# A change to a kernel

A Trainium2 kernel in raw Bass. Each change is traced through the code before it is run; then its result is given, and at the end why.

## The inputs

From the reference program:

~~~python
kernel_name = 'mk_prb_d1_jaxref_r4_b26716'
_drawn_inputs = setup_inputs
def setup_inputs(seed: int=0):
    np.random.seed(seed)
    _w = jnp.asarray
    def _L0_attn_setup():
        import jax, jax.numpy as jnp
        import numpy as np
        import math
        D_MODEL = 512
        NUM_HEADS = 16
        HEAD_DIM = D_MODEL // NUM_HEADS
        key = jax.random.key(seed)
        k_x, k_wqkv, k_bqkv, k_wo, k_bo = jax.random.split(key, 5)
        B, S = (2, 512)
        scale = 1.0 / math.sqrt(D_MODEL)
        return {'x': jax.random.normal(k_x, (B, S, D_MODEL), dtype=jnp.float32), 'w_qkv': jax.random.normal(k_wqkv, (3 * D_MODEL, D_MODEL), dtype=jnp.float32) * scale, 'b_qkv': jax.random.normal(k_bqkv, (3 * D_MODEL,), dtype=jnp.float32) * 0.01, 'w_out': jax.random.normal(k_wo, (D_MODEL, D_MODEL), dtype=jnp.float32) * scale, 'b_out': jax.random.normal(k_bo, (D_MODEL,), dtype=jnp.float32) * 0.01}
    _L0_attn_in = _L0_attn_setup()
    def _L0_ffn_setup():
        import jax, jax.numpy as jnp
        import numpy as np
        HIDDEN = 512
        INTER = 1408
        B, S = (2, 512)
        def _ternary(key, shape):
            return jax.random.randint(key, shape, -1, 2).astype(jnp.float32)
        key = jax.random.key(seed)
        ks = jax.random.split(key, 7)
        x = jax.random.normal(ks[0], (B, S, HIDDEN), dtype=jnp.float32)
        gate_w = _ternary(ks[1], (INTER, HIDDEN))
        up_w = _ternary(ks[2], (INTER, HIDDEN))
        down_w = _ternary(ks[3], (HIDDEN, INTER))
        gate_s = jax.random.uniform(ks[4], (INTER,), minval=0.01, maxval=0.1, dtype=jnp.float32)
        up_s = jax.random.uniform(ks[5], (INTER,), minval=0.01, maxval=0.1, dtype=jnp.float32)
        down_s = jax.random.uniform(ks[6], (HIDDEN,), minval=0.01, maxval=0.1, dtype=jnp.float32)
        return {'x': x, 'gate_w': gate_w, 'up_w': up_w, 'down_w': down_w, 'gate_s': gate_s, 'up_s': up_s, 'down_s': down_s}
    _L0_ffn_in = _L0_ffn_setup()
    _d = {'L0_attn_x': _L0_attn_in['x'], 'L0_attn_w_qkv': _L0_attn_in['w_qkv'], 'L0_attn_b_qkv': _L0_attn_in['b_qkv'], 'L0_attn_w_out': _L0_attn_in['w_out'], 'L0_attn_b_out': _L0_attn_in['b_out'], 'L0_ffn_gate_w': _L0_ffn_in['gate_w'], 'L0_ffn_up_w': _L0_ffn_in['up_w'], 'L0_ffn_down_w': _L0_ffn_in['down_w'], 'L0_ffn_gate_s': _L0_ffn_in['gate_s'], 'L0_ffn_up_s': _L0_ffn_in['up_s'], 'L0_ffn_down_s': _L0_ffn_in['down_s']}
    _x0 = _d['L0_attn_x']
    _d['L0_attn_x'] = jax.random.normal(jax.random.fold_in(jax.random.key(seed), 1), (16, 512, 512), dtype=_x0.dtype)
    del _x0
    return _d
def setup_inputs(seed=0):
    import zlib
    import numpy as np
    out = dict(_drawn_inputs(seed))
    spreads = {}
    factors = {'L0_attn_b_qkv': 8.0, 'L0_attn_b_out': 8.0}
    for name, (base, spread) in spreads.items():
        noise = np.random.default_rng([zlib.crc32(name.encode()), seed]).standard_normal(out[name].shape)
        drawn = base * np.exp(spread * noise) if base else spread * noise
        out[name] = jnp.asarray(drawn.astype(out[name].dtype))
    for name, factor in factors.items():
        out[name] = (out[name] * factor).astype(out[name].dtype)
    return out
~~~

## The kernel

This version passes the check below. Parts that the changes do not touch are left out, as marked.

~~~python
from contextlib import ExitStack
import math
import concourse.bass as bass
from concourse import mybir
F32 = mybir.dt.float32
F16 = mybir.dt.float16
I32 = mybir.dt.int32
ALU = mybir.AluOpType
ACT = mybir.ActivationFunctionType
AX = mybir.AxisListType.X
ABSMAX = bass.bass_isa.ReduceOp.absmax
P = 128
B, S, D = 16, 512, 512
H, HD = 16, 32
FF = 1408
EPS = 1e-5
DC = D // P
TT = S // P
NT = FF // P
QK = 2 * D // P
E3 = 3 * D
HG = P // HD
KQ = 3 * HD
MROWS = 2
KS_ROWS = KQ + MROWS
MSCALE = 1024.0
BIGHALF = 32768.0
OW = 66
HSHIFT = 2.0 ** -7
PW = 1280
POFF = [0, 512, 1024, 896]
AOFF = [(4, 0), (2, 256), (4, 128), (3, 0)]
PARTS = dict(v=3, q=3, k=3, g=2, u=2)
QK_BEFORE = {0: 1, 2: 2, 4: 3}
ITEMS = [("v", 2), ("v", 3)]
# ... lines 36 to 39 left out
STEPS = range(-1, H + 1)
PLACES = {-1: (3, 3, 2)} | {s: (2, 1, 1) for s in range(H - 1)}
def lay_out():
    parts = [(n, k) for n, (kind, _) in enumerate(ITEMS) for k in range(PARTS[kind])]
    placed, ends = {}, {}
    for step, counts in PLACES.items():
# ... lines 46 to 52 left out
PLACED, ENDS = lay_out()
def qk_count(kind, t):
    return 2 * t + (kind == "k") + 1
STACK_DMAS = 6
PER = dict(
# ... lines 58 to 70 left out
LN_SEMS = {"ln_stats", "ln_moments", "ln_vareps", "ln_norm", "ln_hi", "ln_lo", "ln_rstd", "x_loaded",
           "x_turned", "x_t_done"}
QKV, GATE, UP, OUT, DOWN = range(5)
WIDTHS = [E3, FF, FF, D, D]
CHUNKS = [DC, DC, DC, DC, NT]
WB = 512
BLOCKS = [c * w // WB for c, w in zip(CHUNKS, WIDTHS)]
FIRST_BLOCK = [sum(BLOCKS[:i]) for i in range(5)]
GROUP, LAG = 2, 4
GROUPS = [[(FIRST_BLOCK[i] + j, min(GROUP, BLOCKS[i] - j)) for j in range(0, BLOCKS[i], GROUP)]
          for i in range(5)]
MAX_COL = {QKV: 0, "hidden": 1, GATE: 2, UP: 3, OUT: 4, DOWN: 5, "bias": 6}
def groups_until(i):
    return sum(len(g) for g in GROUPS[:i + 1])
def at(b, name, n):
    return b * PER[name] + n
def block_program(nc, x, w_qkv_t, b_qkv, w_out_t, b_out, gate_t, up_t, down_t, gate_s, up_s, down_s, out):
    with ExitStack() as ctx:
        def sb(name, shape, dt=F32):
            return ctx.enter_context(nc.sbuf_tensor(name, shape, dt))
        x_t = sb("x_t", [P, DC, 2, S], F16)
        n_stack, n_v, n_p, n_h, n_o = H * S, TT * H * OW, 8 * PW, 2 * NT * S, 2 * TT * D
        n_weights = 2 * WB * sum(BLOCKS)
        memory = sb("memory", [P, n_weights + 2 * n_stack + n_v + n_p + n_h + n_o], F16)
        stage = sb("stage", [P, 2, 2, 2, S], F16)
# ... lines 96 to 99 left out
        ident = sb("ident", [P, P], F16)
        big_ident = sb("big_ident", [P, P], F16)
        future = sb("future", [P, P], F16)
        bqk = sb("bqk", [P, QK])
        gs = sb("gs", [P, NT])
        us = sb("us", [P, NT])
        tanh_scale = sb("tanh_scale", [P, NT])
        h_scale = sb("h_scale", [P, NT])
        amax = sb("amax", [P, 8])
        amax_all = sb("amax_all", [P, 8])
        two = sb("two", [P, 8])
        inv = sb("inv", [P, 8])
        cst = sb("cst", [P, 8])
        lo_block = sb("lo_block", [P, BLOCKS[GATE] + BLOCKS[UP]])
        lo_max = sb("lo_max", [P, 2])
        lo_flag = sb("lo_flag", [P, 2])
        stats = sb("stats", [P, TT, 6])
        moments = sb("moments", [P, TT, 2])
        vareps = sb("vareps", [P, TT])
# ... lines 119 to 125 left out
        ps = ctx.enter_context(nc.psum_tensor("ps", [P, 8, 512], F32))
# ... lines 127 to 133 left out
        def area(offset, n):
            return memory[:, offset:offset + n]
# ... lines 136 to 149 left out
        x_hl = area(o_p + 2 * TT * D, 2 * TT * D).rearrange("p (w t n) -> p w t n", w=2, t=TT)
        def h_t(w, f, toks=slice(0, S)):
            return h_all[:, NT - 1 - f, w, toks]
        def part_of(w, first_block, n):
            return area(2 * WB * first_block, 2 * WB * n).rearrange("p (j w n) -> p j w n", w=2, n=WB)[:, :, w, :]
        def float32_of(first_block, n):
            return area(2 * WB * (first_block + LAG), 2 * WB * n).bitcast(F32)
        def weight(i, w, chunk, cols):
            at_col = chunk * WIDTHS[i] + cols.start
            block, col = FIRST_BLOCK[i] + at_col // WB, at_col % WB
            n = cols.stop - cols.start
            assert col + n <= WB
            return memory[:, 2 * WB * block + WB * w + col:2 * WB * block + WB * w + col + n]
        sources = [w_qkv_t, gate_t, up_t, w_out_t, down_t]
        sem = {n: ctx.enter_context(nc.semaphore(n)) for n in PER}
        weights_loaded = [ctx.enter_context(nc.semaphore(f"weights_loaded{i}")) for i in range(5)]
        smalls_loaded = ctx.enter_context(nc.semaphore("smalls_loaded"))
        max_found = ctx.enter_context(nc.semaphore("max_found"))
        batch_ready = ctx.enter_context(nc.semaphore("batch_ready"))
        max_reduced = ctx.enter_context(nc.semaphore("max_reduced"))
        scaling = ctx.enter_context(nc.semaphore("scaling"))
        qkv_scaled = ctx.enter_context(nc.semaphore("qkv_scaled"))
        ffn_in_scaled = ctx.enter_context(nc.semaphore("ffn_in_scaled"))
        outs_scaled = ctx.enter_context(nc.semaphore("outs_scaled"))
        w_hi_done = ctx.enter_context(nc.semaphore("w_hi_done"))
        w_lo_done = ctx.enter_context(nc.semaphore("w_lo_done"))
        lo_found = ctx.enter_context(nc.semaphore("lo_found"))
        flags_done = ctx.enter_context(nc.semaphore("flags_done"))
        consts_done = ctx.enter_context(nc.semaphore("consts_done"))
        wait_over = {e: ctx.enter_context(nc.semaphore(f"wait_over_{e}")) for e in ("dve", "pool", "sp")}
        block = ctx.enter_context(nc.Block())
        N_CONSTS = 8
        N_QKV_SCALED = 7
        N_FFN_IN_SCALED = 4
        FFN_SPLIT_STEP = 0
        OUTS_STEP = 2
        POOL_A, POOL_B, POOL_C = 1, 4, 9
        OUTS_SPLIT = {4: (OUT, range(2)), 5: (DOWN, range(0, 2)), 6: (DOWN, range(2, 4)), 7: (DOWN, range(4, 6))}
        @block.sync
        def _(sp):
            sp.dma_start(x_in, x[0].rearrange("(t p) n -> p t n", p=P)).then_inc(sem["x_loaded"], 16)
            def load(i):
                sp.dma_start(float32_of(FIRST_BLOCK[i], BLOCKS[i]).rearrange("p (c n) -> p c n", c=CHUNKS[i]),
                             sources[i].rearrange("(c p) n -> p c n", p=P)).then_inc(weights_loaded[i], 16)
            load(QKV)
            for dst, src in [
                (bqk[:, :], b_qkv[0:2 * D].rearrange("(t p) -> p t", p=P)),
                (bv_bc[:, :], b_qkv[2 * D:E3].partition_broadcast(P)),
                (gs[:, :], gate_s.rearrange("(t p) -> p t", p=P)),
                (us[:, :], up_s.rearrange("(t p) -> p t", p=P)),
                (bout_bc[:, :], b_out.partition_broadcast(P)),
                (downs_bc[:, :], down_s.partition_broadcast(P)),
            ]:
                sp.dma_start(dst, src, allow_slow_non_contiguous=True).then_inc(smalls_loaded, 16)
            for i in (GATE, UP, OUT, DOWN):
                load(i)
            def row(b, last):
                for t in range(DC):
                    for j in range(HG):
                        name = f"stacked{j}"
                        if t:
                            sp.wait_ge(sem[name], at(b, name, 16 * STACK_DMAS * t)).then_inc(wait_over["sp"], 1)
                        for side, dst in enumerate([qs, ks]):
                            if j == 0:
                                sp.wait_ge(sem["qk_lo"], at(b, "qk_lo", 2 * t + side + 1))\
                                  .then_inc(wait_over["sp"], 1)
                            for g in range(3):
                                part = [(0, 0, 1), (0, 1, 0)][side][g]
                                sp.dma_start(dst[g * HD:(g + 1) * HD, t * HG + j, :],
                                             stage[j * HD:(j + 1) * HD, t % 2, side, part, :])\
                                  .then_inc(sem[name], 16)
                sp.wait_ge(sem["pv_ready"], at(b, "pv_ready", H))
                if not last:
                    sp.dma_start(x_in, x[b + 1].rearrange("(t p) n -> p t n", p=P)).then_inc(sem["x_loaded"], 16)
                for t in range(TT):
                    sp.dma_start(res[:, t, :], x[b].rearrange("(t p) n -> p t n", p=P)[:, t, :])\
                      .then_inc(sem["res_loaded"], 16)
                for t in range(TT):
                    sp.wait_ge(sem["out_added"], at(b, "out_added", t + 1))
                    sp.dma_start(out[b].rearrange("(t p) n -> p t n", p=P)[:, t, :], res[:, t, :])\
                      .then_inc(sem["out_stored"], 16)
            row(0, False)
            with sp.Fori(1, B - 1) as b:
                row(b, False)
            row(B - 1, True)
            sp.wait_ge(sem["out_stored"], B * PER["out_stored"])
        @block.tensor
        def _(pe):
            def mm(o, l, r, start, stop):
                return nc.tensor.matmul(o, lhsT=l, rhs=r, start=start, stop=stop, skip_group_check=True)
# ... lines 240 to 251 left out
            turn_x(0)
            pe.wait_ge(w_lo_done, groups_until(QKV))
            has_lo = {}
            def ffn_weights_ready():
                pe.wait_ge(w_lo_done, groups_until(UP))
                pe.wait_ge(flags_done, 1)
                has_lo["gate, up"] = pe.value_load(lo_flag[0:1, 0:1].bitcast(I32))
            def out_weights_ready():
                pe.wait_ge(w_lo_done, groups_until(DOWN))
                pe.wait_ge(flags_done, 2)
                has_lo["down"] = pe.value_load(lo_flag[0:1, 1:2].bitcast(I32))
            def row(b, first, last_row):
                def qk_part(bank, kind, t, k):
                    a, v = [(0, 0), (1, 0), (0, 1)][k]
                    col = (t + (DC if kind == "k" else 0)) * P
                    for c in range(DC):
                        last = mm(ps[:, bank, :], weight(QKV, a, c, slice(col, col + P)), x_t[:, c, v, :],
                                  k == 0 and c == 0, k == 2 and c == DC - 1)
                    if k == 2:
                        last.then_inc(sem["qk_ready"], 1)
                def v_part(bank, t, k):
                    a, v = [(0, 0), (1, 0), (0, 1)][k]
                    for c in range(DC):
                        last = mm(ps[:, bank, :], x_t[:, c, v, t * P:(t + 1) * P], weight(QKV, a, c, slice(2 * D, E3)),
                                  k == 0 and c == 0, k == 2 and c == DC - 1)
                    if k == 2:
                        last.then_inc(sem["v_ready"], 1)
# ... lines 279 to 347 left out
                def max_rows(s):
                    pe.wait_ge(sem["max_lo"], at(b, "max_lo", s + 1))
                    for qt in range(TT):
                        last = mm(ps[0:MROWS, 3, qt * P:(qt + 1) * P], max_hl[:, qt, :], ident[:, :], True, True)
                    last.then_inc(sem["max_rows_ready"], 1)
                def scores(s):
                    pe.wait_ge(sem["max_stored"], at(b, "max_stored", s + 1))
                    for kt in (0, 1, 3, 2):
                        w = S - kt * P
                        last = mm(ps_flat[:, POFF[kt]:POFF[kt] + w], ks[0:KS_ROWS, s, kt * P:(kt + 1) * P],
                                  qs[0:KS_ROWS, s, kt * P:S], True, True)
                    last.then_inc(sem["scores_ready"], 1)
                def values(s):
                    h = s
                    if s == 0:
                        pe.wait_ge(sem["v_lo"], at(b, "v_lo", TT))
                        pe.wait_ge(sem["ones_set"], at(b, "ones_set", 1))
                    else:
                        pe.wait_ge(sem["o_sum"], at(b, "o_sum", s))
# ... lines 367 to 442 left out
        def _(act):
            def split_hi(i, groups):
                for n in groups:
                    done = groups_until(i - 1) + n
                    if done >= 2:
                        act.wait_ge(w_lo_done, done - 1)
                    block, count = GROUPS[i][n]
                    nc.scalar.activation(part_of(0, block, count),
                                         float32_of(block, count).rearrange("p (j n) -> p j n", n=WB), ACT.Copy,
                                         scale=inv[:, MAX_COL[i]:MAX_COL[i] + 1]).then_inc(w_hi_done, 1)
            act.wait_ge(qkv_scaled, 1)
            split_hi(QKV, range(len(GROUPS[QKV])))
            def keep_x(b, first):
                if not first:
                    act.wait_ge(sem["up_ready"], at(b - 1, "up_ready", NT))
                for c in range(DC):
                    act.wait_ge(sem["x_turned"], at(b, "x_turned", c + 1))
                    nc.scalar.copy(x_t[:, c, :, :].rearrange("p w n -> p (w n)"),
                                   ps[:, 4 + c, :].bitcast(F16)).then_inc(sem["x_t_done"], 1)
            keep_x(0, True)
            act.wait_ge(qkv_scaled, N_QKV_SCALED)
            def row(b, first, last_row):
                def qk_hi(bank, kind, t):
                    n = qk_count(kind, t)
                    act.wait_ge(sem["qk_ready"], at(b, "qk_ready", n))
                    tile = t + (DC if kind == "k" else 0)
                    nc.scalar.activation(stage[:, t % 2, int(kind == "k"), 0, :], ps[:, bank, :], ACT.Identity,
                                         bias=bqk[:, tile:tile + 1]).then_inc(sem["qk_hi"], 1)
                def v_hi(t):
                    act.wait_ge(sem["v_biased"], at(b, "v_biased", t + 1))
                    if t == 0 and not (isinstance(b, int) and b == 0):
                        act.wait_ge(sem["out_stored"], at(b - 1, "out_stored", 16 * TT))
                    nc.scalar.copy(vv[:, t, :, 0:HD], hidden_tmp[:, t % 2, :].rearrange("p (h d) -> p h d", h=H))\
                        .then_inc(sem["v_hi"], 1)
                def tanh(bank, f):
                    act.wait_ge(sem["gate_ready"], at(b, "gate_ready", f + 1))
                    if f < 2:
                        act.wait_ge(sem["v_lo"], at(b, "v_lo", TT - 1 + f))
                    else:
                        act.wait_ge(sem["h_lo"], at(b, "h_lo", f - 1))
                    nc.scalar.activation(hidden_tmp[:, f % 2, :], ps[:, bank, :], ACT.Tanh,
                                         scale=tanh_scale[:, f:f + 1]).then_inc(sem["tanh_done"], 1)
                def h_hi(f):
                    act.wait_ge(sem["hidden"], at(b, "hidden", f + 1))
                    nc.scalar.copy(h_t(0, f), hidden_tmp[:, f % 2, :]).then_inc(sem["h_hi"], 1)
                def first_read(step, place):
                    for n in ENDS.get((step, place), []):
                        kind, i = ITEMS[n]
                        if kind in "qk":
                            qk_hi(6 + n % 2, kind, i)
                        elif kind == "g":
                            tanh(6 + n % 2, i)
                def second_read(step, place):
                    for n in ENDS.get((step, place), []):
                        kind, i = ITEMS[n]
                        if kind == "v":
                            v_hi(i)
                        elif kind == "u":
                            h_hi(i)
# ... lines 502 to 505 left out
                for step in STEPS:
                    nxt, val = step + 1, step - 1
                    first_read(step - 1, 2)
                    if 0 <= step < H:
                        act.wait_ge(sem["masked"], at(b, "masked", step + 1))
                        if step >= 2:
                            act.wait_ge(sem["pv_ready"], at(b, "pv_ready", step - 1))
                        nc.scalar.copy(ph[step % 2], p32[step % 2]).then_inc(sem["p_hi"], 1)
                    if 0 <= val:
                        act.wait_ge(sem["pv_ready"], at(b, "pv_ready", val + 1))
                        if val:
                            act.wait_ge(sem["o_sum"], at(b, "o_sum", val))
                        nc.scalar.copy(o_lo_sb[:, :, :], ps[:, 5, 0:TT * OW].rearrange(
                            "p (t w) -> p t w", t=TT)[:, :, HD + 2:OW]).then_inc(sem["o_lo_part"], 1)
                    if nxt < H:
                        act.wait_ge(sem["max_rows_ready"], at(b, "max_rows_ready", nxt + 1))
                        nc.scalar.copy(qs[KQ:KS_ROWS, nxt, :], ps[0:MROWS, 3, :]).then_inc(sem["max_stored"], 1)
                    first_read(step, 0)
                    second_read(step - 1, 2)
                    second_read(step, 0)
                    first_read(step, 1)
                    if nxt < H:
                        act.wait_ge(sem["scores_ready"], at(b, "scores_ready", nxt + 1))
                        if nxt >= 2:
                            act.wait_ge(sem["p_lo"], at(b, "p_lo", nxt - 1))
                        nc.scalar.activation(p32[nxt % 2], ps_flat[:, 0:PW], ACT.Exp,
                                             scale=cst[:, 0:1]).then_inc(sem["exp_done"], 1)
                    second_read(step, 1)
                    if first and step == FFN_SPLIT_STEP:
                        act.wait_ge(ffn_in_scaled, 3)
                        split_hi(GATE, range(len(GROUPS[GATE])))
                        split_hi(UP, range(len(GROUPS[UP])))
                        act.wait_ge(ffn_in_scaled, N_FFN_IN_SCALED)
                    if first and step in OUTS_SPLIT:
                        if step == min(OUTS_SPLIT):
                            act.wait_ge(outs_scaled, 3)
                        split_hi(*OUTS_SPLIT[step])
                for c in range(DC):
                    act.wait_ge(sem["attn_turned"], at(b, "attn_turned", c + 1))
                    if c == 0:
                        act.wait_ge(sem["scores_ready"], at(b, "scores_ready", H))
                    nc.scalar.copy(o_t[:, c, :, :].rearrange("p w n -> p (w n)"),
                                   ps[:, 4 + c, :].bitcast(F16)).then_inc(sem["attn_t_done"], 1)
                if not last_row:
                    keep_x(b + 1, False)
            row(0, True, False)
            with act.Fori(1, B - 1) as b:
                row(b, False, False)
            row(B - 1, False, True)
        @block.vector
        def _(dve):
            v = nc.vector
            def reduce_max(i):
                dve.wait_ge(weights_loaded[i], 16)
                v.tensor_reduce(amax[:, MAX_COL[i]:MAX_COL[i] + 1], float32_of(FIRST_BLOCK[i], BLOCKS[i]), AX,
                                ALU.max, apply_absolute_value=True)\
                    .then_inc(max_found if i == QKV else batch_ready, 1)
            def power_of_two(cols, count, done):
                v.tensor_scalar(amax_all[:, cols], amax_all[:, cols], 2.0 ** -60, None, ALU.max).then_inc(scaling, 1)
                dve.wait_ge(scaling, count + 1)
                v.tensor_scalar(two[:, cols].bitcast(I32), amax_all[:, cols].bitcast(I32), 0x7F800000, None,
                                ALU.bitwise_and).then_inc(scaling, 1)
                dve.wait_ge(scaling, count + 2)
                v.reciprocal(inv[:, cols], two[:, cols]).then_inc(done, 3)
                dve.wait_ge(done, 3)
            def split_lo(i, groups):
                for n in groups:
                    dve.wait_ge(w_hi_done, groups_until(i - 1) + n + 1)
                    block, count = GROUPS[i][n]
                    v.scalar_tensor_tensor(out=part_of(1, block, count),
                                           in0=float32_of(block, count).rearrange("p (j n) -> p j n", n=WB),
                                           scalar=inv[:, MAX_COL[i]:MAX_COL[i] + 1], in1=part_of(0, block, count),
                                           op0=ALU.mult, op1=ALU.subtract).then_inc(w_lo_done, 1)
            def find_lo(col, first_block, n, count):
                v.tensor_reduce(lo_block[:, 0:n], part_of(1, first_block, n).bitcast(I32), AX, ALU.max,
                                apply_absolute_value=True).then_inc(lo_found, 1)
                dve.wait_ge(lo_found, count + 1)
                v.tensor_reduce(lo_max[:, col:col + 1], lo_block[:, 0:n], AX, ALU.max,
                                apply_absolute_value=True).then_inc(lo_found, 1)
            def prepare_qkv():
                dve.wait_ge(smalls_loaded, 16 * 6)
                hid, bias = MAX_COL["hidden"], MAX_COL["bias"]
                v.tensor_tensor(h_scale[:, :], gs[:, :], us[:, :], ALU.mult).then_inc(max_found, 1)
                v.tensor_reduce(amax[:, bias:bias + 1], bqk[:, :], AX, ALU.max, apply_absolute_value=True)\
                    .then_inc(max_found, 1)
                v.tensor_reduce(amax[:, bias + 1:bias + 2], bv_bc[:, :], AX, ALU.max, apply_absolute_value=True)\
                    .then_inc(max_found, 1)
                dve.wait_ge(max_found, 1)
                v.tensor_reduce(amax[:, hid:hid + 1], h_scale[:, :], AX, ALU.max, apply_absolute_value=True)\
                    .then_inc(max_found, 1)
                reduce_max(QKV)
                dve.wait_ge(max_found, 5)
                v.tensor_tensor(amax[:, 0:1], amax[:, 0:1], amax[:, bias:bias + 1], ALU.max).then_inc(max_found, 1)
                dve.wait_ge(max_found, 6)
                v.tensor_tensor(amax[:, 0:1], amax[:, 0:1], amax[:, bias + 1:bias + 2], ALU.max)\
                    .then_inc(batch_ready, 1)
                dve.wait_ge(max_reduced, 1)
                power_of_two(slice(0, 2), 0, qkv_scaled)
                split_lo(QKV, range(len(GROUPS[QKV])))
                v.tensor_scalar(bqk[:, :], bqk[:, :], inv[:, 0:1], None, ALU.mult).then_inc(qkv_scaled, 1)
                v.tensor_scalar(bv_bc[:, :], bv_bc[:, :], inv[:, 0:1], None, ALU.mult).then_inc(qkv_scaled, 1)
                v.tensor_scalar(h_scale[:, :], h_scale[:, :], inv[:, hid:hid + 1], HSHIFT, ALU.mult, ALU.mult)\
                    .then_inc(qkv_scaled, 1)
                v.tensor_scalar(cst[:, 0:1], two[:, 0:1], two[:, 0:1], 1.0 / math.sqrt(HD), ALU.mult, ALU.mult)\
                    .then_inc(qkv_scaled, 1)
                dve.wait_ge(qkv_scaled, N_QKV_SCALED)
            def prepare_ffn_in():
                dve.wait_ge(max_reduced, 2)
                power_of_two(slice(2, 4), 2, ffn_in_scaled)
                v.tensor_scalar(tanh_scale[:, :], gs[:, :], two[:, 2:3], 0.5, ALU.mult, ALU.mult)\
                    .then_inc(ffn_in_scaled, 1)
                split_lo(GATE, range(len(GROUPS[GATE])))
                split_lo(UP, range(len(GROUPS[UP])))
                dve.wait_ge(w_lo_done, groups_until(UP))
                find_lo(0, FIRST_BLOCK[GATE], BLOCKS[GATE] + BLOCKS[UP], 0)
            def scale_outs():
                dve.wait_ge(max_reduced, 3)
                power_of_two(slice(4, 6), 4, outs_scaled)
                v.tensor_tensor(cst[:, 1:2], two[:, 0:1], two[:, 4:5], ALU.mult).then_inc(outs_scaled, 1)
                v.tensor_scalar(cst[:, 2:3], two[:, 1:2], two[:, 2:3], 0.5 / HSHIFT, ALU.mult, ALU.mult)\
                    .then_inc(outs_scaled, 1)
                dve.wait_ge(outs_scaled, 5)
                v.tensor_scalar(cst[:, 2:3], cst[:, 2:3], two[:, 3:4], two[:, 5:6], ALU.mult, ALU.mult)\
                    .then_inc(outs_scaled, 1)
                dve.wait_ge(outs_scaled, 6)
            def layernorm(b, first):
                dve.wait_ge(sem["x_loaded"], at(b, "x_loaded", 16))
                for t in range(TT):
                    v.bn_stats(stats[:, t, :], x_in[:, t, :]).then_inc(sem["ln_stats"], 1)
                for t in range(TT):
                    dve.wait_ge(sem["ln_stats"], at(b, "ln_stats", t + 1)).then_inc(wait_over["dve"], 1)
                    v.bn_aggr(moments[:, t, :], stats[:, t, :]).then_inc(sem["ln_moments"], 1)
                dve.wait_ge(sem["ln_moments"], at(b, "ln_moments", TT))
                v.tensor_scalar(vareps[:, :], moments[:, :, 1], EPS, None, ALU.add).then_inc(sem["ln_vareps"], 1)
            def normalise(b, t):
                dve.wait_ge(sem["ln_rstd"], at(b, "ln_rstd", 1))
                v.tensor_scalar(x_in[:, t, :], x_in[:, t, :], moments[:, t, 0:1], rstd[:, t:t + 1],
                                ALU.subtract, ALU.mult).then_inc(sem["ln_norm"], 1)
                dve.wait_ge(sem["ln_norm"], at(b, "ln_norm", t + 1))
                v.tensor_copy(x_hl[:, 0, t, :], x_in[:, t, :]).then_inc(sem["ln_hi"], 1)
                dve.wait_ge(sem["ln_hi"], at(b, "ln_hi", t + 1))
                v.tensor_tensor(x_hl[:, 1, t, :], x_in[:, t, :], x_hl[:, 0, t, :], ALU.subtract)\
                    .then_inc(sem["ln_lo"], 1)
            layernorm(0, True)
            for t in range(TT):
                normalise(0, t)
            prepare_qkv()
            def row(b, first, last_row):
                def qk_lo(bank, kind, t):
                    n = qk_count(kind, t)
                    dve.wait_ge(sem["qk_hi"], at(b, "qk_hi", n))
                    tile = t + (DC if kind == "k" else 0)
                    v.scalar_tensor_tensor(out=stage[:, t % 2, int(kind == "k"), 1, :], in0=ps[:, bank, :],
                                           scalar=bqk[:, tile:tile + 1],
                                           in1=stage[:, t % 2, int(kind == "k"), 0, :],
                                           op0=ALU.add, op1=ALU.subtract).then_inc(sem["qk_lo"], 1)
                def v_bias(bank, t):
                    dve.wait_ge(sem["v_ready"], at(b, "v_ready", t + 1))
                    if t >= 2:
                        dve.wait_ge(sem["v_lo"], at(b, "v_lo", t - 1))
                    v.tensor_tensor(hidden_tmp[:, t % 2, :], ps[:, bank, :], bv_bc[:, :], ALU.add)\
                        .then_inc(sem["v_biased"], 1)
                def v_lo(t):
                    dve.wait_ge(sem["v_hi"], at(b, "v_hi", t + 1))
                    v.tensor_tensor(vv[:, t, :, HD + 2:OW],
                                    hidden_tmp[:, t % 2, :].rearrange("p (h d) -> p h d", h=H),
                                    vv[:, t, :, 0:HD], ALU.subtract).then_inc(sem["v_lo"], 1)
                def gated(bank, f):
                    dve.wait_ge(sem["tanh_done"], at(b, "tanh_done", f + 1))
                    v.scalar_tensor_tensor(out=hidden_tmp[:, f % 2, :], in0=hidden_tmp[:, f % 2, :], scalar=1.0,
                                           in1=ps[:, bank, :], op0=ALU.add, op1=ALU.mult).then_inc(sem["gated"], 1)
                def hidden(bank, f):
                    dve.wait_ge(sem["gated"], at(b, "gated", f + 1))
                    dve.wait_ge(sem["up_ready"], at(b, "up_ready", f + 1))
                    v.scalar_tensor_tensor(out=hidden_tmp[:, f % 2, :], in0=hidden_tmp[:, f % 2, :],
                                           scalar=h_scale[:, f:f + 1], in1=ps[:, bank, :], op0=ALU.mult,
                                           op1=ALU.mult).then_inc(sem["hidden"], 1)
                def h_lo(f):
                    dve.wait_ge(sem["h_hi"], at(b, "h_hi", f + 1))
                    v.tensor_tensor(h_t(1, f), hidden_tmp[:, f % 2, :], h_t(0, f), ALU.subtract)\
                        .then_inc(sem["h_lo"], 1)
                def first_read(step, place):
                    for n in ENDS.get((step, place), []):
                        kind, i = ITEMS[n]
                        bank = 6 + n % 2
                        if kind == "v":
                            v_bias(bank, i)
                        elif kind in "qk":
                            qk_lo(bank, kind, i)
                        elif kind == "g":
                            gated(bank, i)
                        else:
                            hidden(bank, i)
                def second_read(step, place):
                    for n in ENDS.get((step, place), []):
                        kind, i = ITEMS[n]
                        if kind == "v":
                            v_lo(i)
                        elif kind == "u":
                            h_lo(i)
                def row_max(s):
                    for n, qts in enumerate([(3,), (0, 2), (1,)]):
                        dve.wait_ge(sem["max_scores_ready"], at(b, "max_scores_ready", 3 * s + n + 1))
                        for qt in qts:
                            bank, col = AOFF[qt]
                            v.tensor_reduce(minus_max[:, qt:qt + 1], ps[:, bank, col:col + (qt + 1) * P], AX,
                                            ALU.max, negate=True).then_inc(sem["block_max"], 1)
                    dve.wait_ge(sem["block_max"], at(b, "block_max", 4 * s + 4))
                    v.tensor_scalar(max_hl[:, :, 0], minus_max[:, :], 1.0 / MSCALE, None, ALU.mult)\
                        .then_inc(sem["max_hi"], 1)
                    dve.wait_ge(sem["max_hi"], at(b, "max_hi", s + 1))
                    v.scalar_tensor_tensor(out=max_hl[:, :, 1], in0=minus_max[:, :], scalar=1.0 / MSCALE,
                                           in1=max_hl[:, :, 0], op0=ALU.mult, op1=ALU.subtract)\
                        .then_inc(sem["max_lo"], 1)
                def attention_out(h):
                    o_ps = ps[:, 5, 0:TT * OW].rearrange("p (t w) -> p t w", t=TT)
                    cols = slice(h * HD, (h + 1) * HD)
                    dve.wait_ge(sem["o_lo_part"], at(b, "o_lo_part", h + 1))
                    v.reciprocal(l_recip[:, :], o_ps[:, :, HD]).then_inc(sem["o_recip"], 1)
# ... lines 725 to 728 left out
                                    l_recip[:, :].unsqueeze(2).to_broadcast([P, TT, HD]), ALU.mult)\
                        .then_inc(sem["o_norm"], 1)
                    dve.wait_ge(sem["o_norm"], at(b, "o_norm", h + 1))
                    v.tensor_copy(o_hl[:, 0, :, cols], o_tmp[:, :, :]).then_inc(sem["o_hi"], 1)
                    dve.wait_ge(sem["o_hi"], at(b, "o_hi", h + 1))
                    v.tensor_tensor(o_hl[:, 1, :, cols], o_tmp[:, :, :], o_hl[:, 0, :, cols], ALU.subtract)\
                        .then_inc(sem["o_lo"], 1)
                    dve.wait_ge(sem["o_lo"], at(b, "o_lo", h + 1))
                qk_lo(0, "q", 0)
                qk_lo(1, "k", 0)
                if first:
                    reduce_max(GATE)
                for t in range(2):
                    v_bias(4 + t, t)
                for t in range(2):
                    v_lo(t)
                for step in STEPS[:-2]:
                    nxt, val = step + 1, step - 1
                    row_max(nxt)
                    first_read(step - 1, 2)
                    second_read(step - 1, 1)
                    if 0 <= val:
                        attention_out(val)
                    first_read(step, 0)
                    second_read(step - 1, 2)
                    first_read(step, 1)
                    second_read(step, 0)
                    if first and step == -1:
                        reduce_max(UP)
                    if first and step == FFN_SPLIT_STEP:
                        prepare_ffn_in()
                    if first and step == OUTS_STEP:
                        reduce_max(OUT)
                    if first and step == OUTS_STEP + 1:
                        reduce_max(DOWN)
                    if first and step in OUTS_SPLIT:
                        if step == min(OUTS_SPLIT):
                            scale_outs()
                        split_lo(*OUTS_SPLIT[step])
                        if step == max(OUTS_SPLIT):
                            dve.wait_ge(w_lo_done, groups_until(DOWN))
                            find_lo(1, FIRST_BLOCK[DOWN], BLOCKS[DOWN], 2)
                first_read(H - 2, 2)
                second_read(H - 2, 1)
                second_read(H - 2, 2)
                attention_out(H - 2)
                def combine(t):
                    dve.wait_ge(sem["proj_ready"], at(b, "proj_ready", t + 1))
                    v.scalar_tensor_tensor(out=ffn_out[:, t, :], in0=ps[:, t, :], scalar=cst[:, 1:2],
                                           in1=ffn_out[:, t, :], op0=ALU.mult, op1=ALU.add)\
                        .then_inc(sem["both_added"], 1)
                    dve.wait_ge(sem["both_added"], at(b, "both_added", t + 1))
                    dve.wait_ge(sem["x_plus_bias"], at(b, "x_plus_bias", t + 1))
                    v.tensor_tensor(res[:, t, :], res[:, t, :], ffn_out[:, t, :], ALU.add)\
                        .then_inc(sem["out_added"], 1)
                for t in range(TT):
                    if t == 3 and not last_row:
                        for i in range(TT):
                            normalise(b + 1, i)
# ... lines 788 to 793 left out
                    if t == 0:
                        attention_out(H - 1)
                    if t == 2 and not last_row:
                        layernorm(b + 1, False)
                for t in range(TT):
                    if t == 0:
                        dve.wait_ge(sem["ffn_scaled"], at(b, "ffn_scaled", TT))
                    combine(t)
            row(0, True, False)
            with dve.Fori(1, B - 1) as b:
                row(b, False, False)
            row(B - 1, False, True)
        @block.gpsimd
        def _(pool):
# ... lines 808 to 811 left out
            g.memset(minus_half[:, :], -0.5).then_inc(consts_done, 1)
            pool.wait_ge(consts_done, 4)
            g.affine_select(out=ident[:, :], in_=ident[:, :], compare_op=ALU.not_equal, fill=1.0, base=0,
                            pattern=[[-1, P]], channel_multiplier=1).then_inc(consts_done, 1)
            g.affine_select(out=big_ident[:, :], in_=big_ident[:, :], compare_op=ALU.not_equal, fill=BIGHALF,
                            base=0, pattern=[[-1, P]], channel_multiplier=1).then_inc(consts_done, 1)
            g.affine_select(out=future[:, :], in_=future[:, :], compare_op=ALU.is_ge, fill=-BIGHALF,
                            base=0, pattern=[[-1, P]], channel_multiplier=1).then_inc(consts_done, 1)
            def all_max(cols, count):
                pool.wait_ge(batch_ready, count)
                g.partition_all_reduce(amax_all[:, cols], amax[:, cols], P, ABSMAX).then_inc(max_reduced, 1)
                pool.wait_ge(max_reduced, [1, 3, 5].index(count) + 1)
            def all_lo(col, count):
                pool.wait_ge(lo_found, count)
                g.partition_all_reduce(lo_flag[:, col:col + 1], lo_max[:, col:col + 1], P, ABSMAX)\
                    .then_inc(flags_done, 1)
                pool.wait_ge(flags_done, col + 1)
            def rstd_of(b):
                pool.wait_ge(sem["ln_vareps"], at(b, "ln_vareps", 1))
                g.tensor_tensor(rstd[:, :], vareps[:, :], minus_half[:, :], ALU.pow).then_inc(sem["ln_rstd"], 1)
            rstd_of(0)
            pool.wait_ge(consts_done, N_CONSTS - 1)
            pool.wait_ge(sem["ln_rstd"], 1)
            g.memset(ks[KQ:KS_ROWS, :, :], MSCALE).then_inc(consts_done, 1)
            pool.wait_ge(consts_done, N_CONSTS)
            all_max(slice(0, 2), 1)
            def row(b, first, last_row):
                if not (isinstance(b, int) and b == 0):
                    pool.wait_ge(sem["out_stored"], at(b - 1, "out_stored", 16 * TT))
                edge = vv[:, :, :, HD:HD + 2].rearrange("p k h w -> p (k h) w")
                pool.wait_ge(sem["x_t_done"], at(b, "x_t_done", DC)).then_inc(wait_over["pool"], 1)
                g.memset(edge[:, :, 1:2], 0.0)
                g.memset(edge[:, :, 0:1], 1.0).then_inc(sem["ones_set"], 1)
                def p_lo(s):
                    pool.wait_ge(sem["p_hi"], at(b, "p_hi", s + 1))
                    if s >= 2:
                        pool.wait_ge(sem["pv_ready"], at(b, "pv_ready", s - 1))
                    g.tensor_tensor(pl[s % 2], p32[s % 2], ph[s % 2], ALU.subtract).then_inc(sem["p_lo"], 1)
                for s in range(H + 1):
                    if first and s in (POOL_A, POOL_B, POOL_C):
                        pool.wait_ge(sem["masked"], s)
                    if first and s == POOL_A:
                        all_max(slice(2, 4), 3)
                        all_lo(0, 2)
                    if first and s == POOL_B:
                        all_max(slice(4, 6), 5)
                    if first and s == POOL_C:
                        all_lo(1, 4)
                    if s >= 1:
                        p_lo(s - 1)
                    if s < H:
                        pool.wait_ge(sem["exp_done"], at(b, "exp_done", s + 1)).then_inc(wait_over["pool"], 1)
                        blocks = p32_blocks[s % 2]
                        g.affine_select(out=blocks, in_=blocks, compare_op=ALU.is_ge, fill=0.0, base=0,
                                        pattern=[[0, 3], [1, P]], channel_multiplier=-1)
                        part = p32[s % 2][:, POFF[3]:POFF[3] + P]
                        g.affine_select(out=part, in_=part, compare_op=ALU.is_ge, fill=0.0, base=0,
                                        pattern=[[1, P]], channel_multiplier=-1).then_inc(sem["masked"], 1)
                if not last_row:
                    rstd_of(b + 1)
                for t in range(TT):
                    pool.wait_ge(sem["res_loaded"], at(b, "res_loaded", 16 * TT))
                    g.tensor_tensor(res[:, t, :], res[:, t, :], bout_bc[:, :], ALU.add)\
                        .then_inc(sem["x_plus_bias"], 1)
            row(0, True, False)
            with pool.Fori(1, B - 1) as b:
                row(b, False, False)
            row(B - 1, False, True)
def kernel(L0_attn_x, L0_attn_w_qkv, L0_attn_b_qkv, L0_attn_w_out, L0_attn_b_out, L0_ffn_gate_w, L0_ffn_up_w,
           L0_ffn_down_w, L0_ffn_gate_s, L0_ffn_up_s, L0_ffn_down_s):
# ... lines 882 to 893 left out
    args = {k: nc.dram_tensor(k, a.shape, F32, kind="ExternalInput").ap() for k, a in arrays.items()}
    out = nc.dram_tensor("out", (B, S, D), F32, kind="ExternalOutput").ap()
# ... lines 896 to 899 left out
~~~

## The check

Each version is built for the chip and then run in the instruction-level simulator with its race detector on. The run must end, and the outputs must be finite and agree with the reference within bounds. A version can fail by a data race, a semaphore race, a deadlock, NaN or inf, wrong values, a read of memory that it has not written, or a refusal by the build. The simulator fills memory that was never written with NaN and refuses most reads of bytes that still belong to an earlier tile.

## Change 1, to the kernel above

~~~diff
--- before.py
+++ after.py
@@ -106,6 +106,7 @@
         tanh_scale = sb("tanh_scale", [P, NT])
         h_scale = sb("h_scale", [P, NT])
         amax = sb("amax", [P, 8])
+        part_max = sb("part_max", [P, 4])
         amax_all = sb("amax_all", [P, 8])
         two = sb("two", [P, 8])
         inv = sb("inv", [P, 8])
@@ -164,6 +165,7 @@
         sem = {n: ctx.enter_context(nc.semaphore(n)) for n in PER}
         weights_loaded = [ctx.enter_context(nc.semaphore(f"weights_loaded{i}")) for i in range(5)]
         smalls_loaded = ctx.enter_context(nc.semaphore("smalls_loaded"))
+        part_max_found = [ctx.enter_context(nc.semaphore(f"part_max_found{i}")) for i in range(5)]
         max_found = ctx.enter_context(nc.semaphore("max_found"))
         batch_ready = ctx.enter_context(nc.semaphore("batch_ready"))
         max_reduced = ctx.enter_context(nc.semaphore("max_reduced"))
@@ -181,9 +183,12 @@
         N_CONSTS = 8
         N_QKV_SCALED = 7
         N_FFN_IN_SCALED = 4
-        FFN_SPLIT_STEP = 0
-        OUTS_STEP = 2
-        POOL_A, POOL_B, POOL_C = 1, 4, 9
+        SPLIT_AT_START = {-1: (GATE, range(0, 4)), 0: (UP, range(0, 3))}
+        SPLIT_AT_END = {-1: (GATE, range(4, 6)), 0: (UP, range(3, 6)), 5: (OUT, range(0, 1)), 6: (OUT, range(1, 2))}
+        SPLIT_AT_END |= {s: (DOWN, range(s - 7, s - 6)) for s in range(7, 11)} | {11: (DOWN, range(4, 6))}
+        FFN_FLAG_STEP = 1
+        OUT_MAX_STEP = 2
+        DOWN_MAX_STEPS = [3, 4, 5]
         OUTS_SPLIT = {4: (OUT, range(2)), 5: (DOWN, range(0, 2)), 6: (DOWN, range(2, 4)), 7: (DOWN, range(4, 6))}
         @block.sync
         def _(sp):
@@ -517,6 +522,9 @@
                             act.wait_ge(sem["o_sum"], at(b, "o_sum", val))
                         nc.scalar.copy(o_lo_sb[:, :, :], ps[:, 5, 0:TT * OW].rearrange(
                             "p (t w) -> p t w", t=TT)[:, :, HD + 2:OW]).then_inc(sem["o_lo_part"], 1)
+                    if first and step in SPLIT_AT_START:
+                        act.wait_ge(ffn_in_scaled, N_FFN_IN_SCALED)
+                        split_hi(*SPLIT_AT_START[step])
                     if nxt < H:
                         act.wait_ge(sem["max_rows_ready"], at(b, "max_rows_ready", nxt + 1))
                         nc.scalar.copy(qs[KQ:KS_ROWS, nxt, :], ps[0:MROWS, 3, :]).then_inc(sem["max_stored"], 1)
@@ -531,15 +539,10 @@
                         nc.scalar.activation(p32[nxt % 2], ps_flat[:, 0:PW], ACT.Exp,
                                              scale=cst[:, 0:1]).then_inc(sem["exp_done"], 1)
                     second_read(step, 1)
-                    if first and step == FFN_SPLIT_STEP:
-                        act.wait_ge(ffn_in_scaled, 3)
-                        split_hi(GATE, range(len(GROUPS[GATE])))
-                        split_hi(UP, range(len(GROUPS[UP])))
-                        act.wait_ge(ffn_in_scaled, N_FFN_IN_SCALED)
-                    if first and step in OUTS_SPLIT:
-                        if step == min(OUTS_SPLIT):
+                    if first and step in SPLIT_AT_END:
+                        if SPLIT_AT_END[step][0] == OUT:
                             act.wait_ge(outs_scaled, 3)
-                        split_hi(*OUTS_SPLIT[step])
+                        split_hi(*SPLIT_AT_END[step])
                 for c in range(DC):
                     act.wait_ge(sem["attn_turned"], at(b, "attn_turned", c + 1))
                     if c == 0:
@@ -555,11 +558,17 @@
         @block.vector
         def _(dve):
             v = nc.vector
-            def reduce_max(i):
+            def reduce_max(i, part, parts):
+                first, end = BLOCKS[i] * part // parts, BLOCKS[i] * (part + 1) // parts
+                col = MAX_COL[i]
                 dve.wait_ge(weights_loaded[i], 16)
-                v.tensor_reduce(amax[:, MAX_COL[i]:MAX_COL[i] + 1], float32_of(FIRST_BLOCK[i], BLOCKS[i]), AX,
-                                ALU.max, apply_absolute_value=True)\
-                    .then_inc(max_found if i == QKV else batch_ready, 1)
+                v.tensor_reduce(part_max[:, part:part + 1], float32_of(FIRST_BLOCK[i] + first, end - first), AX,
+                                ALU.max, apply_absolute_value=True).then_inc(part_max_found[i], 1)
+                if part == parts - 1:
+                    dve.wait_ge(part_max_found[i], parts)
+                    v.tensor_reduce(amax[:, col:col + 1], part_max[:, 0:parts], AX, ALU.max)\
+                        .then_inc(max_found if i == QKV else batch_ready, 1)
+                    dve.wait_ge(max_found if i == QKV else batch_ready, [5, 2, 3, 4, 5][i])
             def power_of_two(cols, count, done):
                 v.tensor_scalar(amax_all[:, cols], amax_all[:, cols], 2.0 ** -60, None, ALU.max).then_inc(scaling, 1)
                 dve.wait_ge(scaling, count + 1)
@@ -593,8 +602,7 @@
                 dve.wait_ge(max_found, 1)
                 v.tensor_reduce(amax[:, hid:hid + 1], h_scale[:, :], AX, ALU.max, apply_absolute_value=True)\
                     .then_inc(max_found, 1)
-                reduce_max(QKV)
-                dve.wait_ge(max_found, 5)
+                reduce_max(QKV, 0, 1)
                 v.tensor_tensor(amax[:, 0:1], amax[:, 0:1], amax[:, bias:bias + 1], ALU.max).then_inc(max_found, 1)
                 dve.wait_ge(max_found, 6)
                 v.tensor_tensor(amax[:, 0:1], amax[:, 0:1], amax[:, bias + 1:bias + 2], ALU.max)\
@@ -609,15 +617,12 @@
                 v.tensor_scalar(cst[:, 0:1], two[:, 0:1], two[:, 0:1], 1.0 / math.sqrt(HD), ALU.mult, ALU.mult)\
                     .then_inc(qkv_scaled, 1)
                 dve.wait_ge(qkv_scaled, N_QKV_SCALED)
-            def prepare_ffn_in():
+                reduce_max(GATE, 0, 1)
+            def scale_ffn_in():
                 dve.wait_ge(max_reduced, 2)
                 power_of_two(slice(2, 4), 2, ffn_in_scaled)
                 v.tensor_scalar(tanh_scale[:, :], gs[:, :], two[:, 2:3], 0.5, ALU.mult, ALU.mult)\
                     .then_inc(ffn_in_scaled, 1)
-                split_lo(GATE, range(len(GROUPS[GATE])))
-                split_lo(UP, range(len(GROUPS[UP])))
-                dve.wait_ge(w_lo_done, groups_until(UP))
-                find_lo(0, FIRST_BLOCK[GATE], BLOCKS[GATE] + BLOCKS[UP], 0)
             def scale_outs():
                 dve.wait_ge(max_reduced, 3)
                 power_of_two(slice(4, 6), 4, outs_scaled)
@@ -735,16 +740,27 @@
                         .then_inc(sem["o_lo"], 1)
                     dve.wait_ge(sem["o_lo"], at(b, "o_lo", h + 1))
                 qk_lo(0, "q", 0)
+                if first:
+                    reduce_max(UP, 0, 3)
                 qk_lo(1, "k", 0)
                 if first:
-                    reduce_max(GATE)
+                    reduce_max(UP, 1, 3)
                 for t in range(2):
                     v_bias(4 + t, t)
                 for t in range(2):
                     v_lo(t)
+                if first:
+                    reduce_max(UP, 2, 3)
                 for step in STEPS[:-2]:
                     nxt, val = step + 1, step - 1
                     row_max(nxt)
+                    if first and step in SPLIT_AT_START:
+                        if step == -1:
+                            scale_ffn_in()
+                        split_lo(*SPLIT_AT_START[step])
+                    if first and step == FFN_FLAG_STEP:
+                        dve.wait_ge(w_lo_done, groups_until(UP))
+                        find_lo(0, FIRST_BLOCK[GATE], BLOCKS[GATE] + BLOCKS[UP], 0)
                     first_read(step - 1, 2)
                     second_read(step - 1, 1)
                     if 0 <= val:
@@ -753,21 +769,17 @@
                     second_read(step - 1, 2)
                     first_read(step, 1)
                     second_read(step, 0)
-                    if first and step == -1:
-                        reduce_max(UP)
-                    if first and step == FFN_SPLIT_STEP:
-                        prepare_ffn_in()
-                    if first and step == OUTS_STEP:
-                        reduce_max(OUT)
-                    if first and step == OUTS_STEP + 1:
-                        reduce_max(DOWN)
-                    if first and step in OUTS_SPLIT:
-                        if step == min(OUTS_SPLIT):
-                            scale_outs()
-                        split_lo(*OUTS_SPLIT[step])
-                        if step == max(OUTS_SPLIT):
-                            dve.wait_ge(w_lo_done, groups_until(DOWN))
-                            find_lo(1, FIRST_BLOCK[DOWN], BLOCKS[DOWN], 2)
+                    if first and step in SPLIT_AT_END:
+                        split_lo(*SPLIT_AT_END[step])
+                    if first and step == OUT_MAX_STEP:
+                        reduce_max(OUT, 0, 1)
+                    if first and step in DOWN_MAX_STEPS:
+                        reduce_max(DOWN, DOWN_MAX_STEPS.index(step), len(DOWN_MAX_STEPS))
+                    if first and step == DOWN_MAX_STEPS[-1]:
+                        scale_outs()
+                    if first and step == max(SPLIT_AT_END):
+                        dve.wait_ge(w_lo_done, groups_until(DOWN))
+                        find_lo(1, FIRST_BLOCK[DOWN], BLOCKS[DOWN], 2)
                 first_read(H - 2, 2)
                 second_read(H - 2, 1)
                 second_read(H - 2, 2)
@@ -848,14 +860,16 @@
                         pool.wait_ge(sem["pv_ready"], at(b, "pv_ready", s - 1))
                     g.tensor_tensor(pl[s % 2], p32[s % 2], ph[s % 2], ALU.subtract).then_inc(sem["p_lo"], 1)
                 for s in range(H + 1):
-                    if first and s in (POOL_A, POOL_B, POOL_C):
+                    if first and s == 0:
+                        pool.wait_ge(sem["ones_set"], 1)
+                        all_max(slice(2, 4), 3)
+                    if first and s in (FFN_FLAG_STEP + 1, DOWN_MAX_STEPS[-1] + 1, max(SPLIT_AT_END) + 2):
                         pool.wait_ge(sem["masked"], s)
-                    if first and s == POOL_A:
-                        all_max(slice(2, 4), 3)
+                    if first and s == FFN_FLAG_STEP + 1:
                         all_lo(0, 2)
-                    if first and s == POOL_B:
+                    if first and s == DOWN_MAX_STEPS[-1] + 1:
                         all_max(slice(4, 6), 5)
-                    if first and s == POOL_C:
+                    if first and s == max(SPLIT_AT_END) + 2:
                         all_lo(1, 4)
                     if s >= 1:
                         p_lo(s - 1)
~~~

### Trace

1. Hunks in order.
   - New `part_max` [P,4] and five `part_max_found` semaphores.
   - Constants: `SPLIT_AT_START`, `SPLIT_AT_END`, `FFN_FLAG_STEP` = 1, `OUT_MAX_STEP` = 2, `DOWN_MAX_STEPS` = [3,4,5]. `OUTS_SPLIT` stays.
   - Scalar engine: start-of-step hi splits behind `ffn_in_scaled` 4, and end-of-step hi splits, those of OUT behind `outs_scaled` 3.
   - `reduce_max` takes parts, goes through `part_max`, then writes `amax` and waits for its own result.
   - `prepare_qkv` drops its wait on 5 and gains the GATE maximum. `prepare_ffn_in` becomes `scale_ffn_in` without splits or `find_lo`.
   - Vector row: three UP parts before the loop, splits and flags by step, the OUT and DOWN maxima, and `scale_outs` placed late.
   - GpSimd: `all_max(slice(2, 4), 3)` at s = 0, then `all_lo(0, 2)` at s = 2, `all_max(slice(4, 6), 5)` at s = 6 and `all_lo(1, 4)` at s = 13.

2. Space and operands of `part_max`. It adds 16 bytes per partition, so growth is small. It is float32 in SBUF, written and read by the Vector engine only. The highest column written is 2, and the final reduction reads `part_max[:, 0:parts]`, all of whose columns were written. No unwritten byte is read.

3. Are the partial writes and the final read ordered? The Trainium skill's Vector page says that the pipeline drain does not make a same-engine read-after-write safe. Here `dve.wait_ge(part_max_found[i], parts)` stands between them, with one semaphore per matrix: 1 for QKV, 1 for GATE, 3 for UP, 1 for OUT and 3 for DOWN. Column 0 is reused by the next matrix, and the wait on `[5, 2, 3, 4, 5][i]` holds until the previous final reduction has completed. Closed.

4. Do those five numbers fit the counters? `max_found` receives `h_scale`, the two bias maxima and the hidden maximum, making 4, then QKV makes 5. The following `tensor_tensor` makes 6. `batch_ready` receives 1 at the end of the QKV maximum, then GATE 2, UP 3, OUT 4, DOWN 5. GpSimd waits on 1, 3, 5. All agree.

5. Block ranges of the parts. UP has 4·1408/512 = 11 blocks. Three parts give 0–3, 3–7, 7–11. DOWN has 11·512/512 = 11 blocks and the same cuts. OUT has 4 blocks in one part. Nothing is skipped or counted twice.

6. Can a split overwrite float32 weights before their maximum is read? Float32 block b lies at block slot b + 4. GATE blocks are 12–22, UP 23–33, OUT 34–37, DOWN 38–48. GATE's hi and lo writes end at slot 22, while UP's float32 starts at 27. UP's writes end at slot 33, while OUT's float32 starts at 38. OUT's writes end at 37, while DOWN's starts at 42. Within a matrix, `act.wait_ge(w_lo_done, done - 1)` gives the same lag as before. No overlap.

7. Does the early feed-forward scaling finish? The Vector engine completes UP part 2 before the loop, so `batch_ready` is 3. GpSimd at s = 0 waits on its own `ones_set`, reduces columns 2:4 and raises `max_reduced` to 2. The Vector engine, after `row_max(0)` at step -1, runs `scale_ffn_in`: 3 from the reciprocal plus 1 from `tanh_scale` gives `ffn_in_scaled` 4. The scalar engine waits on exactly 4 in step -1, before the `max_rows_ready` wait. It closes.

8. Group counts. QKV has 6 groups, GATE 6, UP 6, OUT 2, DOWN 6. Step -1 splits GATE 0–3 at the start and 4–5 at the end. Step 0 splits UP 0–2 and 3–5. Both engines use the same tables in the same order, so `w_hi_done` and `w_lo_done` both reach 18 by the end of step 0. The scalar engine's end-of-step -1 split follows the exponential of head 0. The Vector engine's `row_max(0)` precedes it, so no circle forms there.

9. Flags. At step 1 the Vector engine runs `find_lo(0, ...)` after `row_max(2)`, giving `lo_found` 2. GpSimd at s = 2 waits on `masked` 2, signalled by its own s = 1, then on `lo_found` 2. `row_max(2)` needs the tensor engine's score matmuls for head 2. Whether the call of `ffn_weights_ready` precedes those matmuls is in lines left out, so this point stays open and carries no verdict.

10. The output matrices next, with the Vector engine's middle trips by hand. Step 2 ends with `reduce_max(OUT, 0, 1)`, and `batch_ready` is 4. Steps 3 and 4 end with DOWN parts 0 and 1. Neither 2, 3 nor 4 is a key of `SPLIT_AT_END`. At step 5 the key exists: `5: (OUT, range(0, 1))`. What comes first there?

11. The printed order at the end of a Vector step is
   `if first and step in SPLIT_AT_END: split_lo(*SPLIT_AT_END[step])`,
   then `reduce_max(OUT...)`, then `if first and step in DOWN_MAX_STEPS: reduce_max(DOWN, ...)`, then `if first and step == DOWN_MAX_STEPS[-1]: scale_outs()`. With `DOWN_MAX_STEPS[-1]` = 5, step 5 runs `split_lo(OUT, range(0, 1))` before DOWN part 2 and before `scale_outs()`.
   `split_lo` begins with `dve.wait_ge(w_hi_done, groups_until(i - 1) + n + 1)`, which is 18 + 0 + 1 = 19.

12. Who raises `w_hi_done` from 18 to 19? Only `split_hi` on the scalar engine. Its steps 1–4 are not in either table, so the count stays 18. At the end of step 5 it runs `if SPLIT_AT_END[step][0] == OUT: act.wait_ge(outs_scaled, 3)` before `split_hi(OUT, range(0, 1))`. `outs_scaled` rises from 0 only in `scale_outs`, through `power_of_two(slice(4, 6), 4, outs_scaled)`. That call stands on the Vector queue behind the blocked wait on 19.

13. Could another path break the circle? `scale_outs` itself waits on `max_reduced` 3, which needs `batch_ready` 5, given by DOWN part 2, also behind the same wait. GpSimd will therefore stop at s = 6 on `batch_ready` 5. The removed code ran `scale_outs()` at `min(OUTS_SPLIT)` before `split_lo`, with both maxima taken at steps 2 and 3. The new order inverts this. The Vector queue is strict FIFO by the Trainium skill's PSUM page, and a wait in its program stops all that follows. The circle does not depend on timing.

14. Remaining places, briefly. `all_lo(1, 4)` at s = 13 would follow the Vector engine's step 11, and `OUTS_SPLIT` has no use left in the printed lines. Neither is reached: row 0 stops at step 5.

15. Weighing. The partial maxima, their reused columns, the counters and the memory regions all close, and no race shows in steps -1 to 4. The open question of step 9 would also be a hang if it failed. The fault of steps 11–13 is certain on every schedule: the Vector engine awaits `w_hi_done` 19, the scalar engine awaits `outs_scaled` 3, and each is the only supplier of the other. The forecast is a deadlock in row 0 at step 5.

Verdict before the run: it deadlocks (chance of passing: 2 in 100).

### Result

The version deadlocked.

~~~text
DeadlockException: Deadlock detected!
simulate(): machine quiescent with 46 timeline(s) still parked — deadlock:
  core 0 I-1079: parked on SemWait { wait: SyncWait { sync_type: semaphore, id: 147, ant_name: Some("p_lo"), wait_mode: sem_ge_imm, wait_value: Some(6), wait_reg: None }, receive_overhead_ns: 29 }
  core 0 I-1096: parked on DeviceAcqui
~~~

## Trying a fix

Steps 11 to 13 found it. `scale_outs` and `batch_ready` 5 stand behind the wait for `w_hi_done` 19, so GpSimd stops at s = 6 before `p_lo(5)`. That call would raise `p_lo` to the 6 in the message's first, I-1079 line. The I-1096 line is cut.

~~~diff
--- before.py
+++ after.py
@@ -770,6 +770,4 @@
                     first_read(step, 1)
                     second_read(step, 0)
-                    if first and step in SPLIT_AT_END:
-                        split_lo(*SPLIT_AT_END[step])
                     if first and step == OUT_MAX_STEP:
                         reduce_max(OUT, 0, 1)
@@ -778,4 +776,6 @@
                     if first and step == DOWN_MAX_STEPS[-1]:
                         scale_outs()
+                    if first and step in SPLIT_AT_END:
+                        split_lo(*SPLIT_AT_END[step])
                     if first and step == max(SPLIT_AT_END):
                         dve.wait_ge(w_lo_done, groups_until(DOWN))
~~~

DOWN part 2 now gives `batch_ready` 5, GpSimd gives `max_reduced` 3, and `scale_outs` frees the scalar engine before the wait for 19. `find_lo(1, ...)` still follows the last split. Counts and space stay the same, and `p_lo` 6 shows that head 2 was passed. The remaining risk is the unprinted place where the tensor engine waits for `flags_done` 2, now raised only at s = 13; it is likely late enough. Chance of passing: 88 in 100.

The patched version passed the check.

The run confirms that the reorder ends the cycle, and it also passes the points that the trace and the forecast left open, `ffn_weights_ready` and `flags_done` 2, though not on a chip. The patch cures the fault. It adds no wait and gives up no part of the change. Moving the OUT entries of `SPLIT_AT_END` to later steps, with the DOWN entries moved behind them but still ending at step 11, would be another place to mend, untested.

## Why change 1 failed

The deciding rule comes from the code: a wait must not precede, on its own queue, the instruction its supplier needs.

A chip would hang too: the Trainium skill's hang-debugging page names unsatisfiable semaphore waits as a cause (not run).

The trace in hindsight. The forecast before the run of change 1 was right, and steps 11 to 13 decided it. Step 9 left open whether the tensor engine reaches the scores of head 2 before `ffn_weights_ready`, its call being in left-out lines. The patched version keeps that flag placement and passes, which settles the doubt for the simulator.

To carry over. When a change spreads paired split work over steps, list for the first step of each batch what each engine's queue issues in order. Check that the scale its partner waits for is produced before the waiting half of the split.
